# A change to a kernel

A Trainium2 kernel in Tile. Each change is traced through the code before it is run; then its result is given, and at the end why.

## The inputs

From the reference program:

~~~python
kernel_name = 'mk_decoder_postln_d4_seqx_r8_6f4fea'
~~~

The reference program's inputs, by name, type and shape:

~~~text
x: float32 [16, 128, 256]
ctx_2048: float32 [16, 128, 256]
mask_BxSxS2_ff0: float32 [16, 128, 128]
L0_attn_Wq: float32 [256, 2048]
L0_attn_Wk: float32 [256, 2048]
L0_attn_Wv: float32 [256, 2048]
L0_attn_Wa: float32 [256, 16]
L0_attn_ba: float32 [16]
L0_attn_Wb: float32 [256, 16]
L0_attn_bb: float32 [16]
L0_attn_Wg: float32 [256, 2048]
L0_attn_Wo: float32 [2048, 256]
L0_attn_qconv_w: float32 [2048, 1, 4]
L0_attn_qconv_b: float32 [2048]
L0_attn_kconv_w: float32 [2048, 1, 4]
L0_attn_kconv_b: float32 [2048]
L0_attn_vconv_w: float32 [2048, 1, 4]
L0_attn_vconv_b: float32 [2048]
L0_attn_ln_g: float32 [128]
L0_attn_ln_b: float32 [128]
L0_xattn_Wq: float32 [256, 256]
L0_xattn_bq: float32 [256]
L0_xattn_Wk: float32 [256, 256]
L0_xattn_bk: float32 [256]
L0_xattn_Wv: float32 [256, 256]
L0_xattn_bv: float32 [256]
L0_ffn_ln_gamma: float32 [256]
L0_ffn_ln_beta: float32 [256]
L0_ffn_spline_bases: float32 [64, 4, 16]
L0_ffn_spline_slopes: float32 [64, 4, 16]
L0_ffn_output_scale: float32 [64]
L1_attn_W_Q: float32 [16, 256, 16]
L1_attn_W_K: float32 [16, 256, 16]
L1_attn_W_V: float32 [16, 256, 16]
L1_attn_W_G: float32 [256, 256]
L1_attn_W_O: float32 [256, 256]
L1_attn_gn_weight: float32 [256]
L1_attn_gn_bias: float32 [256]
L1_xattn_wq: float32 [256, 256]
L1_xattn_bq: float32 [256]
L1_xattn_wkv: float32 [512, 256]
L1_xattn_bkv: float32 [512]
L1_xattn_wp: float32 [256, 256]
L1_xattn_bp: float32 [256]
L1_ffn_wq_gate: int32 [704, 256]
L1_ffn_s_gate: float32 [704]
L1_ffn_wq_up: int32 [704, 256]
L1_ffn_s_up: float32 [704]
L1_ffn_wq_down: int32 [256, 704]
L1_ffn_s_down: float32 [256]
L2_attn_w_q_down: float32 [192, 256]
L2_attn_q_norm_w: float32 [192]
L2_attn_w_q_up: float32 [3072, 192]
L2_attn_w_kv_down: float32 [128, 256]
L2_attn_kv_norm_w: float32 [64]
L2_attn_w_kv_up: float32 [4096, 64]
L2_attn_w_o: float32 [256, 2048]
L2_ffn_W_g: float32 [1024, 256]
L2_ffn_W_u: float32 [1024, 256]
L2_ffn_W_d: float32 [256, 1024]
L3_attn_W_in: float32 [8512, 256]
L3_attn_conv_w: float32 [4352, 1, 4]
L3_attn_conv_b: float32 [4352]
L3_attn_dt_bias: float32 [64]
L3_attn_A_log: float32 [64]
L3_attn_D_param: float32 [64]
L3_attn_norm_w: float32 [4096]
L3_attn_W_out: float32 [256, 4096]
L3_xattn_gamma: float32 []
L3_ffn_W1: float32 [1024, 256]
L3_ffn_B1: float32 [1024]
L3_ffn_W2: float32 [256, 1024]
L3_ffn_B2: float32 [256]
~~~

## The kernel

This version passes the check below. Parts that the changes do not touch are left out, as marked.

~~~python
import math
from contextlib import ExitStack
import numpy as np
import concourse.bacc as bacc
import concourse.bass as bass
import concourse.tile as tile
from concourse import bass_isa, mybir
from concourse.bass_utils import run_bass_kernel_spmd
F32 = mybir.dt.float32
BF16 = mybir.dt.bfloat16
I32 = mybir.dt.int32
AF = mybir.ActivationFunctionType
ALU = mybir.AluOpType
AX = mybir.AxisListType
PSUM = bass.MemoryType.PSUM
NB = 16
S = 128
D = 256
NG = 4
MAGIC = 12582912.0
BIG = 1.0e30
NSTAGES = 12
class Packer:
    def __init__(self):
        self.at, self.parts, self.n = {}, [], 0
    def add(self, name, a):
        self.at[name] = (self.n, self.n + a.shape[-1])
        self.n += a.shape[-1]
        self.parts.append(a)
    def array(self):
        return np.ascontiguousarray(np.concatenate(self.parts, axis=-1))
def _per_partition(a, width=128):
    a = np.asarray(a)
    n = a.shape[0]
    chunks = -(-n // width)
    if chunks * width != n:
        pad = np.zeros((chunks * width - n,) + a.shape[1:], a.dtype)
        a = np.concatenate([a, pad], axis=0)
    a = a.reshape((chunks, width) + a.shape[1:])
    a = np.moveaxis(a, 1, 0)
    return a.reshape(width, -1)
def _constants():
    f = np.float32
    p = np.arange(128)[:, None]
    t = np.arange(128)[None, :]
    c = {}
    c["ident"] = (p == t).astype(f)
    c["tri_le"] = (p <= t).astype(f)
    c["tri_gt"] = (p > t).astype(f)
    c["tri_s"] = (p <= t).astype(f) / f(128.0)
    lv = [((p >> l) % 2 == 0) & ((t >> l) == (p >> l) + 1) for l in range(7)]
    c["levels"] = np.concatenate([m.astype(f) for m in lv], axis=1)
    c["neg_causal"] = np.where(t > p, f(-(2.0**100)), f(0.0)).astype(f)
    par = (np.arange(128) // 16) % 2
    c["parity"] = np.stack([par == 0, par == 1], axis=1).astype(f)
    c["cidx"] = np.broadcast_to(np.arange(7, -1, -1, dtype=f), (128, 8))
    c["tidx"] = np.broadcast_to(np.arange(63, -1, -1, dtype=f), (128, 64))
    c["iota17"] = np.broadcast_to(np.arange(17, dtype=f), (128, 17))
    c["neghalf"] = np.full((128, 4), -0.5, f)
    gam = (1.0 - np.exp(np.linspace(np.log(1.0 / 32), np.log(1.0 / 64), 16))).astype(f)
    dm = (t - p)[None].astype(np.float64)
    dec = np.where(dm >= 0, gam.astype(np.float64)[:, None, None] ** np.maximum(dm, 0), 0.0)
    dec = dec.reshape(4, 4, 128, 128).transpose(2, 1, 0, 3)
    c["ret_decay"] = dec.reshape(128, 2048).astype(f)
    xscale = (np.arange(0, 16, 2, dtype=f) + f(6.4)) / f(22.4)
    pos = np.arange(128, dtype=f)
    scale = (xscale.astype(np.float64)[None, :] ** (pos[:, None].astype(np.float64) / 64)).astype(f)
    inv = (1.0 / 10000.0 ** (np.arange(8, dtype=np.float64) / 8)).astype(f)
    ang = (pos[:, None] * inv[None, :]).astype(f).astype(np.float64)
    sgn = np.tile(np.array([-1.0, 1.0]), 8)[None, :]
    def terms(sc):
        return (
            np.repeat(np.cos(ang) * sc, 2, axis=1).T,
            (np.repeat(np.sin(ang) * sc, 2, axis=1) * sgn).T,
        )
    cq, sq = terms(scale.astype(np.float64))
    ck, sk = terms(1.0 / scale.astype(np.float64))
    c["xpos_q"] = np.tile(np.concatenate([cq, sq], axis=0), (4, 1)).astype(f)
    c["xpos_kc"] = np.tile(ck, (8, 1)).astype(f)
    c["xpos_ks"] = np.tile(sk, (8, 1)).astype(f)
    inv = (1.0 / 500000.0 ** (np.arange(0, 64, 2, dtype=np.float64) / 64)).astype(f)
    ang = (pos[:, None] * inv[None, :]).astype(f).astype(np.float64)
    sgn = np.tile(np.array([-1.0, 1.0]), 32)[None, :]
    co = np.repeat(np.cos(ang), 2, axis=1)
    si = np.repeat(np.sin(ang), 2, axis=1) * sgn
    c["rope_cT"] = np.tile(co.T, (2, 1)).astype(f)
    c["rope_sT"] = np.tile(si.T, (2, 1)).astype(f)
    c["rope_c"] = co.astype(f)
    c["rope_s"] = si.astype(f)
    return c
def _swap(a, axis):
    n = a.shape[axis]
    return np.take(a, np.arange(n) ^ 1, axis=axis)
def _layout(i):
    i = {k: np.asarray(v) for k, v in i.items()}
    cat = np.concatenate
    d = {}
    d["x"] = i["x"]
    d["ctx"] = i["ctx_2048"]
    d["ctxT"] = i["ctx_2048"].reshape(NB * S, D).T
    d["mask"] = i["mask_BxSxS2_ff0"]
    rows, cols, consts = Packer(), Packer(), Packer()
    def row(name, a):
        rows.add(name, np.asarray(a).reshape(-1))
    def col(name, a, width=128):
        cols.add(name, _per_partition(a, width))
    w = np.stack([i["L0_attn_W" + n].reshape(D, 16, 128) for n in "kqvg"], axis=2)
    d["s0_w"] = w.reshape(D, 16 * 512)
    d["s0_wab"] = cat([i["L0_attn_Wa"], i["L0_attn_Wb"]], axis=1)
    d["s0_wo"] = i["L0_attn_Wo"]
    row("s0_bab", cat([i["L0_attn_ba"], i["L0_attn_bb"]]))
    for n in "kqv":
        col("s0_cw" + n, i[f"L0_attn_{n}conv_w"][:, 0, :])
# ... lines 114 to 119 left out
    col("s1_bk", i["L0_xattn_bk"])
    row("s1_bv", i["L0_xattn_bv"])
    row("s2_g", i["L0_ffn_ln_gamma"])
    row("s2_b", i["L0_ffn_ln_beta"])
# ... lines 124 to 132 left out
    def heads(wt, second):
        both = cat([wt, second], axis=2)
        return both.transpose(1, 0, 2).reshape(D, 512)
    wq, wk = i["L1_attn_W_Q"], i["L1_attn_W_K"]
# ... lines 137 to 182 left out
    col("s9_nw", i["L3_attn_norm_w"])
    row("s9_dtb", i["L3_attn_dt_bias"])
    row("s9_al", i["L3_attn_A_log"])
    row("s10_gamma", i["L3_xattn_gamma"])
    d["s11_w1"] = i["L3_ffn_W1"].T
    d["s11_w2"] = i["L3_ffn_W2"].T
    row("s11_b1", i["L3_ffn_B1"])
    row("s11_b2", i["L3_ffn_B2"])
    for k, v in _constants().items():
        consts.add(k, v)
    d["rows"] = rows.array().reshape(1, -1)
    d["cols"] = cols.array()
    d["consts"] = consts.array()
    d = {k: np.ascontiguousarray(v) for k, v in d.items()}
    return d, {"rows": rows.at, "cols": cols.at, "consts": consts.at}
def bc(ap, *shape):
    return ap.to_broadcast(list(shape))
class Decoder:
    def __init__(self, ctx, nc, tc, aps, out, at, stages):
        self.nc, self.tc, self.a, self.out, self.at = nc, tc, aps, out, at
        self.stages = stages
        self.base = ctx.enter_context(tc.tile_pool(name="base", bufs=1))
        self.small = ctx.enter_context(tc.tile_pool(name="small", bufs=4))
        self.psA = ctx.enter_context(tc.tile_pool(name="psA", bufs=5, space=PSUM))
        self.psB = ctx.enter_context(tc.tile_pool(name="psB", bufs=3, space=PSUM))
        self.setup()
    def ps(self, *shape, dtype=F32):
        return self._bank(self.psA, "A", shape, dtype)
    def pt(self, *shape, dtype=F32):
        return self._bank(self.psB, "B", shape, dtype)
    def _bank(self, pool, tag, shape, dtype):
        n = 512 if dtype == F32 else 1024
        t = pool.tile([128, n], dtype, tag=tag, name="bank" + tag)
        used = math.prod(shape)
        t = t[:, :used]
        if len(shape) > 1:
            names = "abcd"[: len(shape)]
            lhs = " ".join(names)
            t = t.rearrange(
                f"p ({lhs}) -> p {lhs}", **{n: s for n, s in zip(names, shape)}
            )
        return t
    def sm(self, *shape, tag, bufs=None):
        return self.small.tile([128, *shape], F32, tag=tag, name=tag, bufs=bufs)
    def row(self, name):
        lo, hi = self.at["rows"][name]
        return self.rows[:, lo:hi]
    def col(self, name):
        lo, hi = self.at["cols"][name]
        return self.cols[:, lo:hi]
    def const(self, pool, name, engine=None):
        lo, hi = self.at["consts"][name]
        t = pool.tile([128, hi - lo], F32, tag="c_" + name, name="c_" + name)
        (engine or self.nc.sync).dma_start(t, self.a["consts"][:, lo:hi])
        return t
    def setup(self):
        nc, base = self.nc, self.base
        self.ident = self.const(base, "ident")
        self.X = base.tile([128, NB, D], F32, name="X")
# ... lines 242 to 244 left out
        self.xT = base.tile([128, 2, NB * S], F32, name="xT")
        n = self.a["rows"].shape[1]
        self.rows = base.tile([128, n], F32, name="rows")
        nc.gpsimd.dma_start(self.rows, self.a["rows"].to_broadcast([128, n]))
        n = self.a["cols"].shape[1]
        self.cols = base.tile([128, n], F32, name="cols")
        nc.scalar.dma_start(self.cols, self.a["cols"])
        self.neghalf = self.const(base, "neghalf", nc.scalar)
        self.parity = self.const(base, "parity", nc.scalar)
        self.identb = base.tile([128, 128], BF16, name="identb")
        nc.vector.tensor_copy(self.identb, self.ident)
        self.ones = base.tile([128, 1], F32, name="ones")
        nc.vector.memset(self.ones, 1.0)
    def rsqrt(self, out, var, eps, n, scale=None):
        nc = self.nc
        ve = self.sm(4, tag="rs_ve")[:, :n]
        if scale is None:
            nc.gpsimd.tensor_scalar(ve, var, eps, None, ALU.add)
        else:
            nc.gpsimd.tensor_scalar(ve, var, scale, eps, ALU.mult, ALU.add)
        nc.gpsimd.tensor_tensor(out, ve, self.neghalf[:, :n], ALU.pow)
    def moments(self, srcs, eps, tag):
        nc = self.nc
        n = len(srcs)
        mv = self.sm(4, 2, tag=tag + "_mv")
        for j, s in enumerate(srcs):
            st = self.sm(6, tag=tag + "_st", bufs=8)
            nc.vector.bn_stats(st, s)
            nc.vector.bn_aggr(mv[:, j, :], st)
        rstd = self.sm(4, tag=tag + "_rs")
        self.rsqrt(rstd[:, :n], mv[:, :n, 1], eps, n)
        return mv, rstd
    def load_transposed(self, g):
        nc = self.nc
        for half in range(2):
# ... lines 280 to 288 left out
            )
    def finish(self, g, last=False):
        nc = self.nc
        bs = range(4 * g, 4 * g + 4)
        mv, rstd = self.moments([self.X[:, b, :] for b in bs], 1e-5, "ln")
        for j, b in enumerate(bs):
            nc.vector.tensor_scalar(
                self.X[:, b, :], self.X[:, b, :], mv[:, j, 0:1], rstd[:, j : j + 1],
                ALU.subtract, ALU.mult,
            )
        if last:
            nc.sync.dma_start(
                self.out.rearrange("b s d -> s b d")[:, 4 * g : 4 * g + 4, :],
                self.X[:, 4 * g : 4 * g + 4, :],
            )
        else:
            self.load_transposed(g)
    def xTs(self, k, b, n=1):
        return self.xT[:, k, b * S : (b + n) * S]
    def mm(self, out, lhsT, rhs, k=0, n=1):
        self.nc.tensor.matmul(out, lhsT=lhsT, rhs=rhs, start=(k == 0), stop=(k == n - 1))
    def run(self):
# ... lines 311 to 316 left out
        def open_weights(n):
            cm = tc.tile_pool(name=f"w{n}", bufs=1, side=sides[n % 2])
            pool = cm.__enter__()
            weights[n] = (cm, getattr(self, f"w{n}")(pool))
        open_weights(names[0])
        for j, n in enumerate(names):
# ... lines 323 to 325 left out
            with tc.tile_pool(name=f"k{n}", bufs=2, side=sides[n % 2]) as wk:
                getattr(self, f"s{n}")(wk, w, n == names[-1])
            cm.__exit__(None, None, None)
    def w0(self, pool):
        nc = self.nc
        w = {}
        w["tri_le"] = self.const(pool, "tri_le", nc.scalar)
        w["tri_gt"] = self.const(pool, "tri_gt", nc.scalar)
        w["tri_s"] = self.const(pool, "tri_s", nc.scalar)
        w["levels"] = self.const(pool, "levels", nc.scalar)
        w["wab"] = pool.tile([128, 2, 32], F32, name="wab")
        nc.sync.dma_start(w["wab"], self.a["s0_wab"].rearrange("(k p) c -> p k c", p=128))
        return w
    def conv_silu(self, wk, dst, p, cw, cb, tag):
        nc = self.nc
        acc = wk.tile([128, 4, 128], F32, tag=tag + "_acc", name="acc")
        nc.scalar.activation(acc, p, AF.Identity, scale=cw[:, 3:4], bias=cb)
        for s in (1, 2, 3):
            nc.vector.scalar_tensor_tensor(
                acc[:, :, s:], p[:, :, : S - s], cw[:, 3 - s : 4 - s], acc[:, :, s:],
                ALU.mult, ALU.add,
            )
        th = wk.tile([128, 4, 128], F32, tag=tag + "_th", name="th")
        nc.scalar.activation(th, acc, AF.Tanh)
        nc.vector.scalar_tensor_tensor(dst, th, 1.0, acc, ALU.add, ALU.mult)
    def s0(self, wk, w, last):
        nc = self.nc
        one = wk.tile([128, 3 * 64 + 3 * 16 + 2], F32, name="half_cols", bufs=1)
        lo = self.at["cols"]["s0_cwk"][0]
# ... lines 355 to 359 left out
        z = wk.tile([128, NB, 32], F32, name="zab", bufs=1)
        la = wk.tile([128, NB, 16], F32, name="la", bufs=1)
        be = wk.tile([128, NB, 16], F32, name="be", bufs=1)
# ... lines 363 to 372 left out
        tmp = wk.tile([128, NB, 16], F32, name="la_tmp", bufs=1)
        nc.vector.scalar_tensor_tensor(tmp, za, -1.0, za, ALU.mult, ALU.min)
        nc.scalar.activation(tmp, tmp, AF.Exp)
        nc.scalar.activation(tmp, tmp, AF.Ln, bias=1.0)
        nc.vector.scalar_tensor_tensor(la, za, 0.0, tmp, ALU.min, ALU.subtract)
        levels = w["levels"].rearrange("p (l t) -> p l t", l=7)
        for hp in range(8):
            wh = wk.tile([128, 2, 1024], F32, tag="wh", name="wh")
# ... lines 381 to 384 left out
            wo = wk.tile([128, 2, D], F32, tag="wo", name="wo")
# ... lines 386 to 408 left out
    def s0_unit(self, wk, w, levels, g, h, wh, cw, cb, lng, lnb, la, be):
        nc = self.nc
        def t4(tag, bufs=None):
            return wk.tile([128, 4, 128], F32, tag=tag, name=tag, bufs=bufs)
        kq = wk.tile([128, 2, 4, 128], F32, tag="kq", name="kq")
# ... lines 414 to 423 left out
        nc.scalar.activation(gT, p, AF.Tanh, scale=0.5)
# ... lines 425 to 460 left out
        def level(l):
            t = t4("lv", bufs=3)
            nc.gpsimd.tensor_tensor(t, mT, bc(levels[:, l : l + 1, :], 128, 4, 128), ALU.mult)
            return t
# ... lines 465 to 511 left out
        on = t4("on")
# ... lines 513 to 520 left out
        nc.scalar.activation(oT, p, AF.Identity, scale=lng, bias=lnb)
        nc.vector.scalar_tensor_tensor(oT, gT, 1.0, oT, ALU.add, ALU.mult)
        return oT
    def w1(self, pool):
        w = pool.tile([128, 2, 768], F32, name="w1")
        self.nc.sync.dma_start(w, self.a["s1_w"].rearrange("(k p) c -> p k c", p=128))
        return w
    def s1(self, wk, w, last):
        nc = self.nc
        for g in range(NG):
            mask = wk.tile([128, 4, 128], F32, tag="mask", name="mask")
# ... lines 532 to 534 left out
            qk = wk.tile([128, 2, 2, 4, 128], F32, tag="qk", name="qk")
# ... lines 536 to 546 left out
            v = wk.tile([128, 4, D], F32, tag="v1", name="v1")
# ... lines 548 to 560 left out
            sc = wk.tile([128, 4, 128], F32, tag="sc", name="sc")
# ... lines 562 to 573 left out
            scT = wk.tile([128, 4, 128], F32, tag="scT", name="scT")
# ... lines 575 to 586 left out
    def w2(self, pool):
        nc = self.nc
        w = {n: self.const(pool, n, nc.scalar) for n in ("cidx", "tidx", "iota17")}
        w["sl"] = pool.tile([128, 2, 16], F32, name="sl2")
        nc.sync.dma_start(w["sl"], self.a["s2_sl"].rearrange("(c p) g -> p c g", p=128))
        w["tbl"] = pool.tile([64, 132], F32, name="tbl2")
        nc.sync.dma_start(w["tbl"][:, :129], self.a["s2_tbl"])
        return w
    def s2(self, wk, w, last):
        nc = self.nc
        one = dict(bufs=1)
        ss = wk.tile([128, 2], F32, name="ss2", **one)
# ... lines 599 to 603 left out
        slope = wk.tile([128, D], F32, name="slope2", **one)
        nc.vector.tensor_copy(slope, p.rearrange("p c t -> p (c t)"))
        oh_all = wk.tile([128, NB, 64], F32, name="oh2", **one)
        xs_all = wk.tile([128, NB, 4], F32, name="xs2", **one)
        run = wk.tile([128, 2, 64], F32, name="run2", **one)
# ... lines 609 to 611 left out
        for g in range(NG):
            bs = range(4 * g, 4 * g + 4)
            xf = wk.tile([128, 4, D], F32, tag="xf2", name="xf2")
# ... lines 615 to 622 left out
            sg = wk.tile([128, 4, D], F32, tag="sg2", name="sg2")
            nc.scalar.activation(sg, xf, AF.Sign)
            nc.gpsimd.tensor_tensor(sg, sg, bc(slope.unsqueeze(1), 128, 4, D), ALU.mult)
            ts = wk.tile([128, 4, 64], F32, tag="ts2", name="ts2")
# ... lines 627 to 630 left out
            cs = wk.tile([128, 4, 8], F32, tag="cs2", name="cs2")
# ... lines 632 to 663 left out
            away = wk.tile([128, 4, 64], F32, tag="away2", name="away2")
            nc.vector.tensor_scalar(away, oh, -BIG, BIG, ALU.mult, ALU.add)
            for e, (red, comb) in enumerate(((ALU.min, ALU.add), (ALU.max, ALU.subtract))):
                ext = self.sm(4, tag="ext2")
                nc.vector.tensor_reduce(ext, xs, AX.X, red)
                cand = wk.tile([128, 4, 64], F32, tag="cand2", name="cand2")
                nc.vector.tensor_tensor(cand, oh, bc(ext.unsqueeze(2), 128, 4, 64), ALU.mult)
                nc.vector.tensor_tensor(cand, cand, away, comb)
                m = wk.tile([128, 64], F32, tag="m2", name="m2")
# ... lines 673 to 680 left out
        for g in range(NG):
# ... lines 682 to 686 left out
            ohT = wk.tile([64, 4, 128], F32, tag="ohT2", name="ohT2")
            nc.scalar.copy(ohT, p[:64])
            gt = wk.tile([128, 4, 131], F32, tag="gt2", name="gt2")
# ... lines 690 to 704 left out
            ge = wk.tile([128, 16, 17], F32, tag="ge2", name="ge2")
# ... lines 706 to 711 left out
            ohg = wk.tile([128, 16, 16], F32, tag="ohg2", name="ohg2")
            nc.vector.tensor_tensor(ohg, ge[:, :, :16], ge[:, :, 1:], ALU.subtract)
            sel = []
            for e in range(2):
                pr = wk.tile([128, 4, 64], F32, tag="pr2", name="pr2")
# ... lines 717 to 728 left out
            full = wk.tile([128, 4, D], F32, tag="xf2", name="full2")
# ... lines 730 to 738 left out
    def w3(self, pool):
        nc = self.nc
        w = {n: self.const(pool, n, nc.scalar) for n in ("xpos_q", "xpos_kc", "xpos_ks", "ret_decay")}
        w["wqk"] = pool.tile([128, 2, 1536], F32, name="wqk3")
        nc.sync.dma_start(w["wqk"], self.a["s3_wqk"].rearrange("(k p) c -> p k c", p=128))
        w["wvg"] = pool.tile([128, 2, 512], F32, name="wvg3")
        nc.sync.dma_start(w["wvg"], self.a["s3_wvg"].rearrange("(k p) c -> p k c", p=128))
        w["wo"] = pool.tile([128, 2, D], F32, name="wo3")
        nc.sync.dma_start(w["wo"], self.a["s3_wo"].rearrange("(k p) c -> p k c", p=128))
        return w
    def s3(self, wk, w, last):
        nc = self.nc
        dec = w["ret_decay"].rearrange("p (i c t) -> p i c t", i=4, c=4)
        for g in range(NG):
            q = wk.tile([128, 4, 4, 128], F32, tag="q3", name="q3")
            kk = wk.tile([128, 4, 4, 128], F32, tag="k3", name="k3")
            for c in range(4):
# ... lines 756 to 762 left out
                def tab(n):
                    return bc(w[n].unsqueeze(1), 128, 4, 128)
                nc.vector.tensor_tensor(q[:, c], ps[0], tab("xpos_q"), ALU.mult)
                t = wk.tile([128, 4, 128], F32, tag="t3", name="t3")
# ... lines 767 to 769 left out
            for j in range(4):
# ... lines 771 to 774 left out
                v = wk.tile([128, D], F32, tag="v3", name="v3")
                nc.scalar.copy(v, p[:, :D])
                gate = wk.tile([128, D], F32, tag="gate3", name="gate3")
# ... lines 778 to 783 left out
                ret = wk.tile([128, 4, 4, 128], F32, tag="ret3", name="ret3")
# ... lines 785 to 794 left out
                yc = wk.tile([128, 16, 16], F32, tag="yc3", name="yc3")
                nc.vector.tensor_tensor(yc, y, bc(mean.unsqueeze(2), 128, 16, 16), ALU.subtract)
                sq = wk.tile([128, 16, 16], F32, tag="sq3", name="sq3")
# ... lines 798 to 811 left out
    def project(self, wk, y, wo, b, tag, bias=None):
# ... lines 813 to 816 left out
        yT = wk.tile([128, 2, 128], F32, tag="yT" + tag, name="yT")
# ... lines 818 to 827 left out
        rs = self.sm(4, tag="qr" + tag)[:, :n]
        nc.vector.tensor_reduce(s, src, AX.X, ALU.max, apply_absolute_value=True)
# ... lines 830 to 838 left out
    def w4(self, pool):
        nc = self.nc
        w = {}
        for n in ("wq", "wp"):
            w[n] = pool.tile([128, 2, D], F32, name=n + "4")
            nc.sync.dma_start(w[n], self.a["s4_" + n].rearrange("(c p) e -> p c e", p=128))
        w["wkv"] = pool.tile([128, 2, 512], F32, name="wkv4")
        nc.sync.dma_start(w["wkv"], self.a["s4_wkv"].rearrange("(k p) c -> p k c", p=128))
        return w
    def s4(self, wk, w, last):
        nc = self.nc
        wT = {}
        for n in ("wq", "wp"):
# ... lines 852 to 856 left out
            wT[n] = wk.tile([128, 2, D], F32, name=n + "T4", bufs=1)
            nc.scalar.copy(wT[n].rearrange("p k (c f) -> p k c f", c=2), p)
        bkm = wk.tile([128, 2, 2], F32, name="bkm4", bufs=1)
        for par in range(2):
# ... lines 861 to 863 left out
        vaug = [wk.tile([128, 4, 16, 17], F32, name=f"vaug4_{n}", bufs=1) for n in range(2)]
        for t in vaug:
            nc.vector.memset(t[:, :, :, 16:17], 1.0)
        scale = 0.25
        for g in range(NG):
            ctxT = wk.tile([128, 2, 512], F32, tag="ctxT4", name="ctxT4")
# ... lines 870 to 873 left out
            xd = wk.tile([128, 4, D], F32, tag="xd4", name="xd4")
            self.qdq(wk, xd, self.X[:, 4 * g : 4 * g + 4, :], 4, "x4")
            xdT = wk.tile([128, 2, 4, 128], F32, tag="xdT4", name="xdT4")
            self.transpose4(xdT, xd)
            q = wk.tile([128, 2, 4, 128], F32, tag="q4", name="q4")
            kk = wk.tile([128, 2, 4, 2, 128], F32, tag="k4", name="k4")
# ... lines 880 to 907 left out
            o = wk.tile([128, 4, D], F32, tag="o4", name="o4")
            for j in range(4):
# ... lines 910 to 915 left out
                e = wk.tile([128, 4, 4, 128], F32, tag="e4", name="e4")
                eT = wk.tile([128, 4, 4, 128], F32, tag="eT4", name="eT4")
# ... lines 918 to 942 left out
            od = wk.tile([128, 4, D], F32, tag="od4", name="od4")
# ... lines 944 to 947 left out
    def transpose4(self, dst, src):
        nc = self.nc
        for half in range(2):
            p = self.pt(2, 2, 128)
            for j in range(2):
                for k in range(2):
                    nc.tensor.transpose(
                        p[:, k, j, :], src[:, 2 * half + j, 128 * k : 128 * k + 128], self.ident
                    )
            nc.scalar.copy(dst[:, :, 2 * half : 2 * half + 2, :], p)
    HID5 = 704
    def w5(self, pool):
        nc = self.nc
        w = {"gu_i": pool.tile([128, 2, 2, 704], I32, name="gu5i")}
        nc.sync.dma_start(w["gu_i"], self.a["s5_wgu"].rearrange("(k p) m h -> p k m h", p=128))
        w["d_i"] = pool.tile([128, 6, D], I32, name="d5i")
        nc.sync.dma_start(
            w["d_i"][:, :5, :], self.a["s5_wd"][:640, :].rearrange("(c p) d -> p c d", p=128)
        )
        nc.sync.dma_start(w["d_i"][:64, 5, :], self.a["s5_wd"][640:, :])
        return w
    def s5(self, wk, w, last):
        nc = self.nc
        gu = wk.tile([128, 2, 2, 704], F32, name="gu5", bufs=1)
        nc.vector.tensor_scalar(gu, w["gu_i"], 128.0, None, ALU.subtract)
        wd = wk.tile([128, 6, D], F32, name="d5", bufs=1)
        nc.gpsimd.tensor_scalar(wd[:, :5, :], w["d_i"][:, :5, :], 128.0, None, ALU.subtract)
        nc.gpsimd.tensor_scalar(wd[:64, 5, :], w["d_i"][:64, 5, :], 128.0, None, ALU.subtract)
        for g in range(NG):
            hT = wk.tile([128, 6, 512], F32, tag="h5", name="h5")
            for c in range(6):
# ... lines 979 to 987 left out
                t = wk.tile([128, 512], F32, tag="t5", name="t5")
# ... lines 989 to 992 left out
            for half in range(2):
# ... lines 994 to 999 left out
                t = wk.tile([128, 2, D], F32, tag="y5", name="y5")
# ... lines 1001 to 1004 left out
    def w6(self, pool):
        nc = self.nc
        w = {n: self.const(pool, n, nc.scalar) for n in ("rope_cT", "rope_sT", "rope_c", "rope_s", "neg_causal")}
        w["d"] = pool.tile([128, 2, 384], F32, name="wd6")
        nc.sync.dma_start(w["d"], self.a["s6_wd"].rearrange("(k p) c -> p k c", p=128))
        return w
    def s6(self, wk, w, last):
        nc = self.nc
        neg = wk.tile([128, 128], BF16, name="neg6", bufs=1)
        nc.vector.tensor_copy(neg, w["neg_causal"])
        cqT = wk.tile([128, NB * S], F32, name="cqT6", bufs=1)
        cqT2 = wk.tile([64, NB * S], F32, name="cqT26", bufs=1)
        ckT = wk.tile([64, NB * S], F32, name="ckT6", bufs=1)
        krT = wk.tile([128, 2, NB * S], F32, name="krT6", bufs=1)
# ... lines 1019 to 1021 left out
        for b in range(NB):
# ... lines 1023 to 1025 left out
            junk = wk.tile([128, 192], F32, tag="junk6", name="junk6")
# ... lines 1027 to 1032 left out
            t = wk.tile([128, 384], F32, tag="t6", name="t6")
            nc.vector.tensor_scalar(t[:, :192], p[:, :192], rs[:, 0:1], None, ALU.mult)
            nc.vector.tensor_scalar(t[:, 192:256], p[:, 192:256], rs[:, 1:2], None, ALU.mult)
            u = wk.tile([128, 128], F32, tag="u6", name="u6")
# ... lines 1037 to 1053 left out
        scale = 1.0 / math.sqrt(192.0)
        for hq in range(4):
            wq1 = wk.tile([128, 1024], F32, tag="wq16", name="wq16")
            wq2 = wk.tile([64, 1024], F32, tag="wq26", name="wq26")
            wkv = wk.tile([64, 1024], F32, tag="wkv6", name="wkv6")
            wo = wk.tile([128, 4, D], F32, tag="wo6", name="wo6")
# ... lines 1060 to 1066 left out
            for g in range(NG):
                ts = slice(g * 512, g * 512 + 512)
                q = wk.tile([128, 4, 4, 128], F32, tag="q6", name="q6")
                qr = wk.tile([128, 2, 4, 128], F32, tag="qr6", name="qr6")
                kk = wk.tile([128, 4, 4, 128], F32, tag="k6", name="k6")
                v = wk.tile([128, 4, 512], F32, tag="v6", name="v6")
                def up(lo):
                    p = self.ps(4, 128)
                    self.mm(p, wq1[:, lo : lo + 128], cqT[:, ts], 0, 2)
                    self.mm(p, wq2[:, lo : lo + 128], cqT2[:, ts], 1, 2)
                    return p
# ... lines 1078 to 1082 left out
                for n in range(2):
                    p = up(512 + 128 * n)
                    t = wk.tile([128, 4, 128], F32, tag="e6", name="t26")
# ... lines 1086 to 1097 left out
                for j in range(4):
# ... lines 1099 to 1108 left out
                    e = wk.tile([128, 4, 128], F32, tag="e6", name="e6")
                    rs = self.sm(4, tag="rse6")
                    for h in range(4):
# ... lines 1112 to 1114 left out
                        )
                    nc.vector.reciprocal(rs, rs)
                    nc.gpsimd.tensor_tensor(e, e, bc(rs.unsqueeze(2), 128, 4, 128), ALU.mult)
                    p = self.pt(4, 128)
                    for h in range(4):
                        nc.tensor.transpose(p[:, h, :], e[:, h, :], self.ident)
                    eT = wk.tile([128, 4, 128], F32, tag="eT6", name="eT6")
                    nc.vector.tensor_copy(eT, p)
                    p = self.ps(4, 128)
                    for h in range(4):
                        self.mm(p[:, h, :], v[:, j, 128 * h : 128 * h + 128], eT[:, h, :])
                    oT = wk.tile([128, 4, 128], F32, tag="oT6", name="oT6")
                    nc.vector.tensor_copy(oT, p)
# ... lines 1128 to 1131 left out
                if hq == 3:
                    self.finish(g, last)
    def w7(self, pool):
        return None
    def s7(self, wk, w, last):
        self.width_attention(wk, None, last)
    def w10(self, pool):
        return None
    def s10(self, wk, w, last):
        self.width_attention(wk, self.row("s10_gamma"), last)
    def width_attention(self, wk, gamma, last):
        nc = self.nc
        scale = 0.25
        vaug = [wk.tile([128, 2, 4, 8, 17], F32, name=f"vaug7_{n}", bufs=1) for n in range(2)]
        for t in vaug:
            nc.vector.memset(t.rearrange("p n j h d -> p (n j h) d")[:, :, 16:17], 1.0)
        for g in range(NG):
            bsl = slice(4 * g, 4 * g + 4)
            ctx = wk.tile([128, 4, D], F32, tag="ctx7", name="ctx7")
            nc.sync.dma_start(ctx, self.a["ctx"][bsl].rearrange("b s d -> s b d"))
            ctxT = wk.tile([128, 2, 512], F32, tag="ctxT7", name="ctxT7")
            nc.sync.dma_start(
                ctxT,
                self.a["ctxT"][:, g * 512 : g * 512 + 512].rearrange("(k p) t -> p k t", p=128),
            )
            va = vaug[g % 2]
            for n in range(2):
                nc.gpsimd.tensor_copy(
                    va[:, n].rearrange("p j h d -> p (j h) d")[:, :, :16],
                    ctxT[:, n, :].rearrange("p (h d) -> p h d", d=16),
                )
            ceo = wk.tile([128, 4, 2, D], F32, tag="ceo7", name="ceo7")
            for par in range(2):
                nc.vector.tensor_scalar(
                    ceo[:, :, par, :], ctx, self.parity[:, par : par + 1], None, ALU.mult
                )
            for j in range(4):
                b = 4 * g + j
                po = self.pt(2, 128)
                for mc in range(2):
                    e = wk.tile([128, 8, D], F32, tag="e7", name="e7")
                    eT = wk.tile([128, 2, 8, 128], F32, tag="eT7", name="eT7")
                    nm = self.sm(8, tag="nm7")
                    banks = [self.ps(2, D) for _ in range(4)]
                    for i in range(4):
                        r = slice(32 * i, 32 * i + 32)
                        self.mm(banks[i], self.X[r, b, 128 * mc : 128 * mc + 128], ceo[r, j])
                    for i in range(4):
                        ni = nm[:, 2 * i : 2 * i + 2]
                        nc.vector.tensor_reduce(ni, banks[i], AX.X, ALU.max)
                        nc.vector.tensor_scalar(ni, ni, -scale, None, ALU.mult)
                        for par in range(2):
                            nc.scalar.activation(
                                e[:, 2 * i + par, :], banks[i][:, par, :], AF.Exp,
                                scale=scale, bias=ni[:, par : par + 1],
                            )
                    for n in range(2):
                        for hh in range(2):
                            p = self.pt(4, 128)
                            for h in range(4):
                                nc.tensor.transpose(
                                    p[:, h, :], e[:, 4 * hh + h, 128 * n : 128 * n + 128], self.ident
                                )
                            if hh:
                                nc.vector.tensor_copy(eT[:, n, 4 * hh : 4 * hh + 4, :], p)
                            else:
                                nc.scalar.copy(eT[:, n, 4 * hh : 4 * hh + 4, :], p)
                    p = self.ps(8, 17)
                    for h in range(8):
                        for n in range(2):
                            self.mm(p[:, h, :], eT[:, n, h, :], va[:, n, j, h, :], n, 2)
                    rs = self.sm(8, tag="rs7")
                    nc.vector.reciprocal(rs, p[:, :, 16])
                    o = wk.tile([128, 8, 16], F32, tag="o7", name="o7")
                    nc.vector.tensor_tensor(
                        o, p[:, :, :16], bc(rs.unsqueeze(2), 128, 8, 16), ALU.mult
                    )
                    nc.tensor.transpose(po[:, mc, :], o.rearrange("p h d -> p (h d)"), self.ident)
                xb = self.X[:, b, :]
                pf = po.rearrange("p m t -> p (m t)")
                if gamma is None:
                    nc.vector.tensor_tensor(xb, pf, xb, ALU.add)
                else:
                    nc.vector.scalar_tensor_tensor(xb, pf, gamma, xb, ALU.mult, ALU.add)
            self.finish(g, last)
    def w8(self, pool):
        nc = self.nc
        w = {"gu": pool.tile([128, 2, 2, 1024], F32, name="gu8")}
        nc.sync.dma_start(w["gu"], self.a["s8_wgu"].rearrange("(k p) m h -> p k m h", p=128))
        w["d"] = pool.tile([128, 8, D], F32, name="d8")
        nc.sync.dma_start(w["d"], self.a["s8_wd"].rearrange("(c p) d -> p c d", p=128))
        return w
    def quantise(self, wk, src, tag):
# ... lines 1225 to 1228 left out
        s = self.sm(4, tag="s" + tag)[:, :n]
        nc.vector.tensor_reduce(am, src, AX.X, ALU.max, apply_absolute_value=True)
        nc.vector.reciprocal(s, am)
        nc.vector.tensor_scalar(s, s, 127.0, None, ALU.mult)
        q = wk.tile([128, n, m], BF16, tag="q" + tag, name="q" + tag)
        for j in range(n):
            t = wk.tile([128, m], F32, tag="t" + tag, name="t" + tag)
# ... lines 1236 to 1238 left out
    def s8(self, wk, w, last):
        nc = self.nc
        gu = wk.tile([128, 2, 2, 1024], BF16, name="sgu8", bufs=1)
# ... lines 1242 to 1244 left out
        for g in range(NG):
            bs = range(4 * g, 4 * g + 4)
            mv, rstd = self.moments([self.X[:, b, :] for b in bs], 1e-8, "ln8")
            xh = wk.tile([128, 4, D], F32, tag="xh8", name="xh8")
# ... lines 1249 to 1260 left out
            qT = wk.tile([128, 2, 512], BF16, tag="qT8", name="qT8")
# ... lines 1262 to 1265 left out
            rsb = wk.tile([128, 512], F32, tag="rsb8", name="rsb8")
            nc.scalar.copy(rsb, p.rearrange("p j t -> p (j t)"))
            hT = wk.tile([128, 8, 512], F32, tag="h8", name="h8")
            for c in range(8):
# ... lines 1270 to 1275 left out
                t = wk.tile([128, 512], F32, tag="t28", name="t28")
# ... lines 1277 to 1287 left out
    def w9(self, pool):
        nc = self.nc
        w = {n: self.const(pool, n, nc.scalar) for n in ("tri_le", "tri_gt")}
        w["bcd"] = pool.tile([128, 2, 320], F32, name="bcd9")
        nc.sync.dma_start(w["bcd"], self.a["s9_wbcd"].rearrange("(k p) c -> p k c", p=128))
        return w
    def s9(self, wk, w, last):
        nc = self.nc
        one = dict(bufs=1)
        half = wk.tile([128, 34 * 5], F32, name="half9", **one)
        lo = self.at["cols"]["s9_cw"][0]
# ... lines 1299 to 1301 left out
        dt = wk.tile([128, NB, 64], F32, name="dt9", **one)
        da = wk.tile([128, NB, 64], F32, name="da9", **one)
        ea = wk.tile([128, 64], F32, name="ea9", **one)
# ... lines 1305 to 1316 left out
        nc.scalar.activation(da, da, AF.Ln, bias=1.0)
# ... lines 1318 to 1322 left out
        gm = wk.tile([128, NB, 128], F32, name="gm9", **one)
        tri4 = bc(w["tri_le"].unsqueeze(1), 128, 4, 128)
        for g in range(NG):
            bcT = wk.tile([128, 2, 4, 128], F32, tag="bcT9", name="bcT9")
# ... lines 1327 to 1335 left out
        yacc = wk.tile([128, NB, D], F32, name="yacc9", **one)
        sq = wk.tile([128, NB * S], F32, name="sq9", **one)
        for cp in range(16):
            wzx = wk.tile([128, 2, 512], F32, tag="wzx9", name="wzx9")
# ... lines 1340 to 1343 left out
            wo = wk.tile([128, 2, D], F32, tag="wo9", name="wo9")
# ... lines 1345 to 1387 left out
    def s9_unit(self, wk, w, g, c, wzx, cw, cb, dt, da, gm, sq):
        nc = self.nc
        def t4(tag, bufs=None):
            return wk.tile([128, 4, 128], F32, tag=tag, name=tag, bufs=bufs)
# ... lines 1392 to 1397 left out
        nc.scalar.activation(th, p, AF.Tanh, scale=0.5)
# ... lines 1399 to 1408 left out
        xdt = wk.tile([128, 4, 2, 64], F32, tag="xdt9", name="xdt9")
# ... lines 1410 to 1413 left out
        for hh in range(2):
# ... lines 1415 to 1435 left out
        else:
            s2 = wk.tile([128, 512], F32, tag="s29", name="s29")
# ... lines 1438 to 1440 left out
    def w11(self, pool):
        nc = self.nc
        w = {"w1": pool.tile([128, 2, 1024], F32, name="w111")}
        nc.sync.dma_start(w["w1"], self.a["s11_w1"].rearrange("(k p) h -> p k h", p=128))
        w["w2"] = pool.tile([128, 8, D], F32, name="w211")
        nc.sync.dma_start(w["w2"], self.a["s11_w2"].rearrange("(c p) d -> p c d", p=128))
        return w
    def s11(self, wk, w, last):
        nc = self.nc
        wq, sw = {}, {}
        for n in ("w1", "w2"):
            src = w[n].rearrange("p a b -> p (a b)")
            am = wk.tile([128, 1], F32, name=f"am_{n}", bufs=1)
            nc.vector.tensor_reduce(am, src, AX.X, ALU.max, apply_absolute_value=True)
            al = wk.tile([128, 1], F32, name=f"al_{n}", bufs=1)
            nc.gpsimd.partition_all_reduce(al, am, 128, bass_isa.ReduceOp.max)
            s = wk.tile([128, 1], F32, name=f"s_{n}", bufs=1)
# ... lines 1458 to 1460 left out
            q = wk.tile(list(w[n].shape), BF16, name=f"q_{n}", bufs=1)
# ... lines 1462 to 1464 left out
        for g in range(NG):
# ... lines 1466 to 1472 left out
            xqT = wk.tile([128, 2, 4, 128], BF16, tag="xqT11", name="xqT11")
            nc.scalar.copy(xqT, p)
            for j in range(4):
                b = 4 * g + j
                h = wk.tile([128, 1, 1024], F32, tag="h11", name="h11")
# ... lines 1478 to 1492 left out
                hqT = wk.tile([128, 8, 128], BF16, tag="hqT11", name="hqT11")
# ... lines 1494 to 1497 left out
                y = wk.tile([128, D], F32, tag="y11", name="y11")
# ... lines 1499 to 1501 left out
def build(nc, arrays, at, stages):
    aps = {
        k: nc.dram_tensor(f"in_{k}", v.shape, mybir.dt.from_np(v.dtype), kind="ExternalInput").ap()
        for k, v in arrays.items()
    }
    out = nc.dram_tensor("out_x", (NB, S, D), F32, kind="ExternalOutput").ap()
    with tile.TileContext(nc) as tc, ExitStack() as ctx:
        Decoder(ctx, nc, tc, aps, out, at, stages).run()
def kernel(**inputs):
    arrays, at = _layout(inputs)
    nc = bacc.Bacc("TRN2", target_bir_lowering=False, num_devices=1)
    build(nc, arrays, at, range(NSTAGES))
    r = run_bass_kernel_spmd(nc, [{f"in_{k}": v for k, v in arrays.items()}], core_ids=[0])
    return r.results[0]["out_x"]
~~~

## The check

Each version is built for the chip and then run in the instruction-level simulator with its race detector on. The run must end, and the outputs must be finite and agree with the reference within bounds. A version can fail by a data race, a semaphore race, a deadlock, NaN or inf, wrong values, a read of memory that it has not written, or a refusal by the build. The simulator fills memory that was never written with NaN and refuses most reads of bytes that still belong to an earlier tile. Tile gives a tile its slot at its first write; tiles of one tag take their slots in the order in which the code first writes them, while other ready work may be reordered; a deadlock over slots is found when the kernel is built. The race detector takes semaphore waits and drains, with what follows from them, as order. Queue order serves between TensorE's matmuls and transposes, except in the row-tile case below; on another engine it does not order a compute instruction's write after an earlier compute instruction's read, whatever the distance. It also counts as data races, when nothing orders them, two engines on one PSUM bank and 32-partition quadrant, reads included; two matmuls from different row tiles of one tiling mode into one bank and quadrant; and two Pool instructions in which different Q7 cores both read or both write the same 16 partitions, the cores being counted from each operand's start partition. A wait on an engine's compute instruction covers its earlier compute instructions. Most reads of SBUF or PSUM bytes last written under another tensor's name are refused, padding included.

## Change 1, to the kernel above

~~~diff
--- before.py
+++ after.py
@@ -53,6 +53,7 @@
     c["neg_causal"] = np.where(t > p, f(-(2.0**100)), f(0.0)).astype(f)
     par = (np.arange(128) // 16) % 2
     c["parity"] = np.stack([par == 0, par == 1], axis=1).astype(f)
+    c["one_of_32"] = np.broadcast_to((np.arange(32) == 0).astype(f), (128, 32))
     c["cidx"] = np.broadcast_to(np.arange(7, -1, -1, dtype=f), (128, 8))
     c["tidx"] = np.broadcast_to(np.arange(63, -1, -1, dtype=f), (128, 64))
     c["iota17"] = np.broadcast_to(np.arange(17, dtype=f), (128, 17))
@@ -99,6 +100,22 @@
     d["ctx"] = i["ctx_2048"]
     d["ctxT"] = i["ctx_2048"].reshape(NB * S, D).T
     d["mask"] = i["mask_BxSxS2_ff0"]
+    ctx = i["ctx_2048"]
+    tok = np.arange(S)
+    par = (tok // 16) % 2
+    eo = np.zeros((S, NB, 2, D), np.float32)
+    for e in range(2):
+        eo[par == e, :, e, :] = ctx.transpose(1, 0, 2)[par == e]
+    d["ctx_eo"] = eo.reshape(S, -1)
+    e1 = eo.copy()
+    for e in range(2):
+        e1[(tok % 32) == 16 * (1 - e), :, e, :] = 1.0
+    d["ctx_e1"] = e1.reshape(S, -1)
+    vp = np.zeros((2, 128, NB, 8, 32), np.float32)
+    cv = ctx.transpose(2, 0, 1).reshape(2, 128, NB, 8, 16)
+    vp[:, :, :, 0::2, :16] = cv[:, :, :, 0::2]
+    vp[:, :, :, 1::2, 16:] = cv[:, :, :, 1::2]
+    d["ctx_vp"] = vp.transpose(1, 2, 0, 3, 4).reshape(128, -1)
     rows, cols, consts = Packer(), Packer(), Packer()
     def row(name, a):
         rows.add(name, np.asarray(a).reshape(-1))
@@ -197,6 +214,14 @@
     return d, {"rows": rows.at, "cols": cols.at, "consts": consts.at}
 def bc(ap, *shape):
     return ap.to_broadcast(list(shape))
+def in_flight(units, n):
+    active, units = [], iter(units)
+    while True:
+        while len(active) < n and (u := next(units, None)) is not None:
+            active.append(u)
+        if not active:
+            return
+        active = [u for u in active if next(u, active) is not active]
 class Decoder:
     def __init__(self, ctx, nc, tc, aps, out, at, stages):
         self.nc, self.tc, self.a, self.out, self.at = nc, tc, aps, out, at
@@ -1132,88 +1157,105 @@
                 if hq == 3:
                     self.finish(g, last)
     def w7(self, pool):
-        return None
+        return self.const(pool, "one_of_32", self.nc.scalar)
     def s7(self, wk, w, last):
-        self.width_attention(wk, None, last)
+        self.width_attention(wk, w, None, last)
     def w10(self, pool):
-        return None
+        return self.const(pool, "one_of_32", self.nc.scalar)
     def s10(self, wk, w, last):
-        self.width_attention(wk, self.row("s10_gamma"), last)
-    def width_attention(self, wk, gamma, last):
+        self.width_attention(wk, w, self.row("s10_gamma"), last)
+    def width_attention(self, wk, one, gamma, last):
+        nc = self.nc
+        npad = [wk.tile([128, 512], F32, name=f"npad7_{n}", bufs=1) for n in range(3)]
+        for t in npad:
+            nc.gpsimd.memset(t, 0.0)
+        in_flight(
+            (self.width_unit(wk, one, gamma, npad[b % 3], b, last) for b in range(NB)), 3
+        )
+    def width_unit(self, wk, one, gamma, npad, b, last):
         nc = self.nc
         scale = 0.25
-        vaug = [wk.tile([128, 2, 4, 8, 17], F32, name=f"vaug7_{n}", bufs=1) for n in range(2)]
-        for t in vaug:
-            nc.vector.memset(t.rearrange("p n j h d -> p (n j h) d")[:, :, 16:17], 1.0)
-        for g in range(NG):
-            bsl = slice(4 * g, 4 * g + 4)
-            ctx = wk.tile([128, 4, D], F32, tag="ctx7", name="ctx7")
-            nc.sync.dma_start(ctx, self.a["ctx"][bsl].rearrange("b s d -> s b d"))
-            ctxT = wk.tile([128, 2, 512], F32, tag="ctxT7", name="ctxT7")
-            nc.sync.dma_start(
-                ctxT,
-                self.a["ctxT"][:, g * 512 : g * 512 + 512].rearrange("(k p) t -> p k t", p=128),
-            )
-            va = vaug[g % 2]
-            for n in range(2):
-                nc.gpsimd.tensor_copy(
-                    va[:, n].rearrange("p j h d -> p (j h) d")[:, :, :16],
-                    ctxT[:, n, :].rearrange("p (h d) -> p h d", d=16),
+        eo = wk.tile([128, 2, D], F32, tag="eo7", name="eo7", bufs=3)
+        e1 = wk.tile([128, 2, D], F32, tag="e17", name="e17", bufs=3)
+        vp = wk.tile([128, 2, 8, 32], F32, tag="vp7", name="vp7", bufs=3)
+        cs = slice(b * 512, b * 512 + 512)
+        nc.sync.dma_start(eo.rearrange("p r n -> p (r n)"), self.a["ctx_eo"][:, cs])
+        nc.sync.dma_start(e1.rearrange("p r n -> p (r n)"), self.a["ctx_e1"][:, cs])
+        nc.sync.dma_start(vp.rearrange("p k h d -> p (k h d)"), self.a["ctx_vp"][:, cs])
+        xb = self.X[:, b, :]
+        for mc in range(2):
+            banks = [self.ps(2, D) for _ in range(4)]
+            for i in range(4):
+                r = slice(32 * i, 32 * i + 32)
+                self.mm(banks[i], self.X[r, b, 128 * mc : 128 * mc + 128], eo[r])
+            for i in range(4):
+                lo = 128 * mc + 32 * i + 16
+                nc.vector.tensor_reduce(
+                    npad[:, lo : lo + 241 : 240], banks[i], AX.X, ALU.max, negate=True
                 )
-            ceo = wk.tile([128, 4, 2, D], F32, tag="ceo7", name="ceo7")
+            yield
+        pm = self.pt(2, 2, 128)
+        for r in range(2):
+            for mc in range(2):
+                lo = 256 * r + 128 * mc
+                self.mm(pm[:, r, mc, :], npad[:, lo : lo + 128], self.ident)
+        xp = wk.tile([128, 2, D], F32, tag="xp7", name="xp7")
+        for r in range(2):
+            nc.vector.scalar_tensor_tensor(
+                xp[:, r, :], xb, self.parity[:, r : r + 1],
+                pm[:, r].rearrange("p m t -> p (m t)"), ALU.mult, ALU.add,
+            )
+        yield
+        e = wk.tile([128, 2, 4, 2, D], F32, tag="e7", name="e7")
+        for n in range(2):
+            banks = [self.ps(2, D) for _ in range(4)]
             for par in range(2):
-                nc.vector.tensor_scalar(
-                    ceo[:, :, par, :], ctx, self.parity[:, par : par + 1], None, ALU.mult
+                for i in range(4):
+                    r = slice(32 * i, 32 * i + 32)
+                    self.mm(banks[i][:, par, :], e1[r, par, 128 * n : 128 * n + 128], xp[r, par, :])
+            for i in range(4):
+                nc.scalar.activation(e[:, n, i], banks[i], AF.Exp, scale=scale)
+            yield
+        pd = self.pt(512)
+        for n in range(2):
+            for i in range(4):
+                self.mm(
+                    pd[32 * i : 32 * i + 32, :], one, e[:, n, i].rearrange("p r t -> p (r t)"), n, 2
                 )
-            for j in range(4):
-                b = 4 * g + j
-                po = self.pt(2, 128)
-                for mc in range(2):
-                    e = wk.tile([128, 8, D], F32, tag="e7", name="e7")
-                    eT = wk.tile([128, 2, 8, 128], F32, tag="eT7", name="eT7")
-                    nm = self.sm(8, tag="nm7")
-                    banks = [self.ps(2, D) for _ in range(4)]
-                    for i in range(4):
-                        r = slice(32 * i, 32 * i + 32)
-                        self.mm(banks[i], self.X[r, b, 128 * mc : 128 * mc + 128], ceo[r, j])
-                    for i in range(4):
-                        ni = nm[:, 2 * i : 2 * i + 2]
-                        nc.vector.tensor_reduce(ni, banks[i], AX.X, ALU.max)
-                        nc.vector.tensor_scalar(ni, ni, -scale, None, ALU.mult)
-                        for par in range(2):
-                            nc.scalar.activation(
-                                e[:, 2 * i + par, :], banks[i][:, par, :], AF.Exp,
-                                scale=scale, bias=ni[:, par : par + 1],
-                            )
-                    for n in range(2):
-                        for hh in range(2):
-                            p = self.pt(4, 128)
-                            for h in range(4):
-                                nc.tensor.transpose(
-                                    p[:, h, :], e[:, 4 * hh + h, 128 * n : 128 * n + 128], self.ident
-                                )
-                            if hh:
-                                nc.vector.tensor_copy(eT[:, n, 4 * hh : 4 * hh + 4, :], p)
-                            else:
-                                nc.scalar.copy(eT[:, n, 4 * hh : 4 * hh + 4, :], p)
-                    p = self.ps(8, 17)
-                    for h in range(8):
-                        for n in range(2):
-                            self.mm(p[:, h, :], eT[:, n, h, :], va[:, n, j, h, :], n, 2)
-                    rs = self.sm(8, tag="rs7")
-                    nc.vector.reciprocal(rs, p[:, :, 16])
-                    o = wk.tile([128, 8, 16], F32, tag="o7", name="o7")
-                    nc.vector.tensor_tensor(
-                        o, p[:, :, :16], bc(rs.unsqueeze(2), 128, 8, 16), ALU.mult
-                    )
-                    nc.tensor.transpose(po[:, mc, :], o.rearrange("p h d -> p (h d)"), self.ident)
-                xb = self.X[:, b, :]
-                pf = po.rearrange("p m t -> p (m t)")
-                if gamma is None:
-                    nc.vector.tensor_tensor(xb, pf, xb, ALU.add)
-                else:
-                    nc.vector.scalar_tensor_tensor(xb, pf, gamma, xb, ALU.mult, ALU.add)
-            self.finish(g, last)
+        po = self.pt(D)
+        for k in range(4):
+            for i in range(4):
+                n, par = k // 2, k % 2
+                self.mm(
+                    po[32 * i : 32 * i + 32, :], vp[:, n, 2 * i + par, :], e[:, n, i, par, :], k, 4
+                )
+        ds = wk.tile([128, 4, 128], F32, tag="ds7", name="ds7")
+        nc.scalar.copy(ds.rearrange("p k t -> p (k t)"), pd)
+        yield
+        pr = self.pt(2, 2, 128)
+        for k in range(4):
+            nc.tensor.transpose(pr[:, k // 2, k % 2, :], ds[:, k, :], self.ident)
+        rr = self.sm(2, 4, 2, tag="rr7")
+        nc.vector.reciprocal(
+            rr.rearrange("p m i r -> p r m i"), pr[:, :, :, 0:128:32]
+        )
+        rw = wk.tile([128, 2, 8, 16], F32, tag="rw7", name="rw7")
+        nc.vector.tensor_copy(rw, bc(rr.rearrange("p m i r -> p m (i r)").unsqueeze(3), 128, 2, 8, 16))
+        yield
+        pb = self.pt(2, 128)
+        for mc in range(2):
+            self.mm(pb[:, mc, :], rw[:, mc].rearrange("p h d -> p (h d)"), self.ident)
+        rb = wk.tile([128, D], F32, tag="rb7", name="rb7")
+        nc.scalar.copy(rb, pb.rearrange("p m t -> p (m t)"))
+        y = wk.tile([128, D], F32, tag="y7", name="y7")
+        nc.vector.tensor_tensor(y, po, rb, ALU.mult)
+        if gamma is None:
+            nc.gpsimd.tensor_tensor(xb, xb, y, ALU.add)
+        else:
+            nc.vector.scalar_tensor_tensor(xb, y, gamma, xb, ALU.mult, ALU.add)
+        if b % 4 == 3:
+            yield
+            self.finish(b // 4, last)
     def w8(self, pool):
         nc = self.nc
         w = {"gu": pool.tile([128, 2, 2, 1024], F32, name="gu8")}
~~~

### Trace

1. The hunks, in order.
   - `_constants` gains `one_of_32`, [128, 32], with column 0 equal to one.
   - `_layout` gains DRAM arrays `ctx_eo`, `ctx_e1` and `ctx_vp`, each [128, 8192].
   - `in_flight(units, n)` is a new round-robin driver of generators.
   - `w7`/`w10` return a [128, 32] tile and `s7`/`s10` pass it on.
   - `width_attention` makes three `npad7_*` tiles and drives 16 `width_unit` generators, 3 at a time.
   - `width_unit` uses tags `eo7`, `e17`, `vp7` (bufs=3); `xp7`, `e7`, `ds7`, `rw7`, `rb7`, `y7` (pool default); `rr7` in `small`; PSUM tag A through `ps` and tag B through `pt`.

2. Host arrays. A unit takes `cs = slice(b * 512, b * 512 + 512)`: b=0 gives 0:512, b=7 gives 3584:4096, b=15 gives 7680:8192. For `ctx_eo` and `ctx_e1` a block is 2·256 = 512 columns; for `ctx_vp` it is 2·8·32 = 512. All three widths agree, and the DMAs write whole tiles before any read. `_layout` is partly left out, but the added lines are complete. No fault here.

3. Indices of `npad`. `lo = 128 * mc + 32 * i + 16` runs from 16 to 240. The slice `lo : lo + 241 : 240` names lo and lo+240, so at most 480, inside 512. The output is [128, 2], matching the reduction of [128, 2, 256] over X. Column lo+240 equals 256 + 128·mc + 32·i, which is the r=1 half at row 32i. For r=0 the negated maximum lands at row 32i+16, whose parity is 1, so the masked `xb` is zero there, and `ctx_e1` holds 1.0 at `tok % 32 == 16`. The subtraction of the maximum is therefore correct. The remaining columns come from `nc.gpsimd.memset(t, 0.0)`, so nothing unwritten is read.

4. Operand legality. The score matmuls use rows 32i:32i+32, with a separate bank for each row tile. `pd` and `po` are written in 32-partition slices by K=128 matmuls: these are column tiles, which may share a bank on disjoint quadrants according to the PSUM page of the Trainium skill. Each quadrant opens its own group, so one group's start clears no other quadrant's bits. `scalar_tensor_tensor` for `xp` and the product `y` each have one PSUM tensor input. The gpsimd add takes only SBUF operands. The view `pr[:, :, :, 0:128:32]` is [128, 2, 2, 4], and so is the rearranged `rr`. Nothing illegal is visible.

5. How do the generators interleave? The inner loop fills `active` to three before the first advance. Then `[u for u in active if next(u, active) is not active]` moves each by one yield; a yield gives None, so the unit stays. Units 0, 1 and 2 therefore run in lockstep. Each unit has these segments:
   - 1 and 2: maxima for mc=0 and 1, with 4 A banks each.
   - 3: `pm`, `xp`.
   - 4 and 5: scores and exp for n=0 and 1, with 4 A banks each.
   - 6: `pd`, `po`, `ds`.
   - 7: `pr`, `rr`, `rw`.
   - 8: `pb`, `rb`, `y`.

   In round k, segment k of units 0, 1 and 2 is emitted in that order.

6. Segments 1 and 2 and tag A. The pool has 5 slots (`psA`, bufs=5). Four banks are written and then reduced in the same segment. Nothing in A is held across a yield there, so unit 1's banks wait only for unit 0's reductions. That much progresses.

7. Is `xp7` deep enough? It has no bufs argument, so the pool of `run` gives `bufs=2`. In round 3 the writes are `xp`(0), `xp`(1), `xp`(2). `xp`(2) needs the slot of `xp`(0). The last readers of `xp`(0) are the score matmuls of unit 0 with n=1, in round 5. Those write tag A banks that the code writes after unit 2's n=0 banks of round 4. Unit 2's banks are first written by matmuls reading `xp`(2). First writes within tag A follow code order, so there is a cycle: `xp`(2) waits for `xp`(0) to be released, which waits for unit 0's n=1 banks, which come behind unit 2's n=0 banks, which wait for `xp`(2). Reordering other ready work cannot put unit 0's n=1 banks ahead within the tag.

8. Does `e7` show the same? It too has 2 slots. `e`(2) in round 4 needs the release of `e`(0), whose readers are the `pd` and `po` matmuls of round 6. Those need `e`(0) for n=1, from unit 0's four A banks of round 5. Even if `xp` were available, unit 2's n=0 scores hold 4 of 5 A slots until the exps write `e`(2). Only one of unit 0's four n=1 banks could then start; its remaining banks would wait on unit 2's. This is a second cycle.

9. Tag B in rounds 6 to 8. `psB` has bufs=3. `pd` is freed by `nc.scalar.copy(ds...)`, which does not need `po`, so in turn `po`(0), `po`(1) and `po`(2) can all be placed. Each is held until `nc.vector.tensor_tensor(y, po, rb, ALU.mult)` in segment 8. Round 7 then asks for `pr`(0) with three of three slots occupied. `po`(0) is freed only after `rb`(0), which needs `pb`(0), which needs `rw`(0), which needs `rr`(0), which reads `pr`(0). `pr`(0) is later than `po`(2) in the tag's order. A third cycle, independent of the `wk` depths.

10. Remaining places. `eo7`, `e17` and `vp7` have three slots for three units, so they suffice. `npad[b % 3]` is reused only by unit b+3, which starts after unit b has ended or reached its last segment; Tile tracks that reuse. At b=3 the extra yield before `finish` is harmless. `run`, which calls `s7`, is partly left out and is not needed: `__init__` and both pool depths are printed.

11. Weighing. Values, operands and indices look sound. Three slot cycles appear in the first group of units, units 0 to 2. They depend on the printed depths (2, 5 and 3) and on first-write order within a tag, not on timing. The `xp7` cycle is met first, and the build would be expected to report a deadlock over slots before any simulation. The remaining doubt is whether the scheduler might order these writes more freely, or whether some builder check would object earlier. The forecast is a deadlock.

Verdict before the run: it deadlocks (chance of passing: 4 in 100).

### Result

The version deadlocked.

~~~text
DeadlockException: Deadlock detected!
Tile e17_26409 (needed by I-26412, InstDMACopy from kernel.py::1183) is waiting for a slot of tag 'e17' (without tag= or offset=, a tile's tag is its name) of pool 'k7' (bufs=3); all of that tag's slots are held by e17_26061, e17_26079, e17_26097.
Tile vp7_26410 (needed by I-26413, InstDMACopy from kernel.py::1184) is waiting for a slot of tag 'vp7' (without tag= or offset=, a tile's tag is its name) of pool 'k7' (bufs=3); all of that tag's slots are held by vp7_26062, vp7_26080, vp7_26098.
Tile eo7_26789 (needed by I-26792, InstDMACopy from kernel.py::1182) is waiting for a slot of tag 'eo7' (without tag= or offset=, a tile's tag is its name) of pool 'k7' (bufs=3); all of that tag's slots are held by eo7_26408, eo7_26426, eo7_26444.
Tile xp7_26171 (needed by I-26172, InstTensorScalarPtr from kernel.py::1204) is waiting for a slot of tag 'xp7' (without tag= or offset=, a tile's tag is its name) of pool 'k7' (bufs=2); all of that tag's slots are held by xp7_26155, xp7_26163.
Tile bankB_26301 (needed by I-26302, InstMatmult from kernel.py::334) is waiting for a slot of tag 'B' of pool 'psB' (bufs=3); all of that tag's slots are held by bankB_26166, bankB_26273, bankB_26282.
If the tiles on a line above must be live at the same time, raise bufs= for their tag or give some of them another tag.
  line 1555, in kernel: build(nc, arrays, at, range(NSTAGES))
  line 1550, in build: with tile.TileContext(nc) as tc, ExitStack() as ctx:
~~~

## Trying a fix

Step 7 found the reported cycle: `xp7_26171` waits while `xp7_26155` and `xp7_26163` hold both slots. The k7 and bankB lines belong to the same stalled state. Steps 8 and 9 name two further cycles, so `xp7`, `e7` and the held `po` all need mending; `ds7` and `rw7` also cross a yield.

~~~diff
--- before.py
+++ after.py
@@ -1200,5 +1200,5 @@
                 lo = 256 * r + 128 * mc
                 self.mm(pm[:, r, mc, :], npad[:, lo : lo + 128], self.ident)
-        xp = wk.tile([128, 2, D], F32, tag="xp7", name="xp7")
+        xp = wk.tile([128, 2, D], F32, tag="xp7", name="xp7", bufs=3)
         for r in range(2):
             nc.vector.scalar_tensor_tensor(
@@ -1207,5 +1207,5 @@
             )
         yield
-        e = wk.tile([128, 2, 4, 2, D], F32, tag="e7", name="e7")
+        e = wk.tile([128, 2, 4, 2, D], F32, tag="e7", name="e7", bufs=3)
         for n in range(2):
             banks = [self.ps(2, D) for _ in range(4)]
@@ -1230,6 +1230,8 @@
                     po[32 * i : 32 * i + 32, :], vp[:, n, 2 * i + par, :], e[:, n, i, par, :], k, 4
                 )
-        ds = wk.tile([128, 4, 128], F32, tag="ds7", name="ds7")
+        ds = wk.tile([128, 4, 128], F32, tag="ds7", name="ds7", bufs=3)
         nc.scalar.copy(ds.rearrange("p k t -> p (k t)"), pd)
+        av = wk.tile([128, D], F32, tag="av7", name="av7", bufs=3)
+        nc.scalar.copy(av, po)
         yield
         pr = self.pt(2, 2, 128)
@@ -1240,5 +1242,5 @@
             rr.rearrange("p m i r -> p r m i"), pr[:, :, :, 0:128:32]
         )
-        rw = wk.tile([128, 2, 8, 16], F32, tag="rw7", name="rw7")
+        rw = wk.tile([128, 2, 8, 16], F32, tag="rw7", name="rw7", bufs=3)
         nc.vector.tensor_copy(rw, bc(rr.rearrange("p m i r -> p m (i r)").unsqueeze(3), 128, 2, 8, 16))
         yield
@@ -1249,5 +1251,5 @@
         nc.scalar.copy(rb, pb.rearrange("p m t -> p (m t)"))
         y = wk.tile([128, D], F32, tag="y7", name="y7")
-        nc.vector.tensor_tensor(y, po, rb, ALU.mult)
+        nc.vector.tensor_tensor(y, av, rb, ALU.mult)
         if gamma is None:
             nc.gpsimd.tensor_tensor(xb, xb, y, ALU.add)
~~~

Every `wk` tile that crosses a yield now has three slots for three units, and no PSUM tile crosses one: `av` frees `po` in its own segment. The additions cost 24 KiB per partition, 16 of them for `e7`; the printed tiles of `s6` already take more than those of `s7` would, so space should suffice. Arithmetic is unchanged. A race or wrong values hidden behind the deadlock remain the main risk. Chance of passing: 85 in 100.

The patched version passed the check.

The run confirms that the build gets past the slots and that the check passes; the patched version was not run on a chip. The patch cures the fault and keeps three units in flight, for 24 KiB and one copy more. "`xp7`, `e7` and the held `po` all need mending" is not shown: no hunk ran alone. Nor does "Every `wk` tile that crosses a yield now has three slots" hold: `npad7_0` to `npad7_2` are single-slot tiles, one per unit.

## Why change 1 failed

The deciding rule, from the section "The check", is that tiles of one tag are first written in code order. A slot wait in tag `xp7` could therefore close into a cycle through tag A, which no reordering of ready work opens. Before the change `width_attention` had no `yield`: each token block was written through to its end before the next began, so a freeing read never came behind a later block's tiles.

On a chip. The build stops while the instructions are being ordered, so no program exists and nothing reaches a chip.

The trace in hindsight. Step 7 decided it: the message names its `xp7` wait and the holders of both slots; the part through tag A follows from the code.

Step 8 is false in "its remaining banks would wait on unit 2's": the fifth A slot can serve unit 0's four n=1 banks in turn, each freed by its own exp into `e`(0), so "a second cycle" does not follow (not run). Step 11 counts it again in "Three slot cycles".

Step 9 is false in "`po`(0), `po`(1) and `po`(2) can all be placed": `ds7` also has 2 slots. `ds`(2) needs `ds`(0) released by `pr`(0), which comes after `po`(2) in tag B, so `pd`(2) keeps the third slot. A cycle remains there, not reached. The patched version does not have it: it copies `po` to `av` before the `yield` and gives `ds7` three slots.

The result settles the doubt about scheduler freedom.

To carry over. When units are interleaved by generators, compare the units in flight with `bufs` for each tag held across a `yield`, and check whether the freeing read needs a tile that comes later in another tag's first-write order.
